# A change to a kernel

A Trainium2 kernel in raw Bass. Each change is traced through the code before it is run; then its result is given, and at the end why.

## The inputs

From the reference program:

~~~python
kernel_name = 'mk_cond_seq_d4_seqx_r4_57fb8c'
~~~

The reference program's inputs, by name, type and shape:

~~~text
x: float32 [2, 1024, 256]
cond_1024: float32 [2, 256]
L0_cond_Wm: float32 [256, 1536]
L0_cond_bm: float32 [1536]
L0_cond_Lam_re: float32 [64]
L0_cond_Lam_im: float32 [64]
L0_cond_B_re: float32 [64, 256]
L0_cond_B_im: float32 [64, 256]
L0_cond_C_re: float32 [256, 64]
L0_cond_C_im: float32 [256, 64]
L0_cond_D_diag: float32 [256]
L0_cond_log_step: float32 [64]
L0_cond_Wc: float32 [256, 512]
L0_cond_bc: float32 [512]
L0_cond_W1: float32 [256, 1024]
L0_cond_b1: float32 [1024]
L0_cond_W2: float32 [1024, 256]
L0_cond_b2: float32 [256]
L1_cond_norm1_w: float32 [256]
L1_cond_film1_w: float32 [256, 512]
L1_cond_film1_b: float32 [512]
L1_cond_q_w: float32 [256, 256]
L1_cond_q_b: float32 [256]
L1_cond_k_w: float32 [256, 256]
L1_cond_k_b: float32 [256]
L1_cond_v_w: float32 [256, 256]
L1_cond_v_b: float32 [256]
L1_cond_proj_w: float32 [256, 256]
L1_cond_proj_b: float32 [256]
L1_cond_norm2_w: float32 [256]
L1_cond_film2_w: float32 [256, 512]
L1_cond_film2_b: float32 [512]
L1_cond_mlp_w1: float32 [256, 1024]
L1_cond_mlp_b1: float32 [1024]
L1_cond_mlp_w2: float32 [1024, 256]
L1_cond_mlp_b2: float32 [256]
L2_cond_ln_g: float32 [256]
L2_cond_ln_b: float32 [256]
L2_cond_W1: float32 [256, 256]
L2_cond_b1: float32 [256]
L2_cond_W2: float32 [256, 8192]
L2_cond_b2: float32 [8192]
L3_cond_ln_g: float32 [256]
L3_cond_ln_b: float32 [256]
L3_cond_Wg: float32 [256, 256]
L3_cond_bg: float32 [256]
L3_cond_Wb: float32 [256, 256]
L3_cond_bb: float32 [256]
L3_cond_Wqkv: float32 [768, 256]
L3_cond_bqkv: float32 [768]
L3_cond_Wp: float32 [256, 256]
L3_cond_bp: float32 [256]
L3_cond_W1: float32 [1024, 256]
L3_cond_b1: float32 [1024]
L3_cond_W2: float32 [256, 1024]
L3_cond_b2: float32 [256]
~~~

## The kernel

This version passes the check below. Parts that the changes do not touch are left out, as marked.

~~~python
from contextlib import ExitStack
import numpy as np
import concourse.bass as bass
from concourse import mybir
F32 = mybir.dt.float32
BF16 = mybir.dt.bfloat16
F32R = mybir.dt.float32r
I32 = mybir.dt.int32
ALU = mybir.AluOpType
ACT = mybir.ActivationFunctionType
AX_X = mybir.AxisListType.X
P = 128
B, T, D = 2, 1024, 256
KB = D // P
NT = T // P
HALF = 512
NC = T // HALF
TPC = HALF // P
TWO = NT // 2
# ... lines 20 to 23 left out
GH = 4
NG = HEADS // GH
# ... lines 26 to 39 left out
UNIT = GH * TPC
NUNIT = B * NG * NC
NMAX = NUNIT * UNIT
NSTEP = NUNIT * NT
LEAD = UNIT + 10
# ... lines 45 to 67 left out
def mlps(layer, turn, between, after):
    order, ups = [(turn, 0)], 0
    for d in range(B * NTILE):
        more = list(between.get(d, []))
        while ups < min(B * NTILE, d + 1 + LAG + max(0, 2 - d % NF if d else 0)):
            order += more[:1] + [(f"u{layer}", ups)]
            more = more[1:]
            if ups == NTILE - 1:
                order.append((turn, 1))
# ... lines 77 to 82 left out
SCHED = [("nr", 0), ("nn", 0), ("gk", 0), ("ba", 0), ("n0", 0), ("sx", 1), ("bu", 0), ("gg", 0), ("sq", 1), ("cg", 0), ("as", 0), ("bu", 1), ("gr", 0), ("gg", 1),
         ("an", 0), ("nn", 1), ("ya", 0), ("n0", 1), ("ad", 0), ("gc", 0), ("cg", 1), ("y0", 0), ("yn", 0), ("ad", 1), ("bu", 2),
         ("ad", 2), ("ws", 0), ("bu", 3), ("yn", 1), ("gk", 1), ("lr", 0), ("bg", 0), ("ma", 0), ("ya", 1), ("lr", 1),
         ("y0", 1), ("mb", 0)]
FIRST = mlps(0, "m", {0: [None, ("ws", 1), ("yn", 2), ("yn", 3), None, ("lr", 2)], 4: [("lr", 3)], 6: [("gb", 0)],
                      8: [None, None, None, ("lr", 4)], 11: [("lr", 5)], 13: [("lr", 6)], 16: [None, None, None, ("lr", 7)]},
             {NTILE - 1: [("h0", 0)], B * NTILE - 6: [("wt", 0)], B * NTILE - 5: [("wh", 0)], B * NTILE - 4: [("wv", 0)],
              B * NTILE - 3: [("n1", 0)]})
SCHED += FIRST[1:] + [("h0", 1)]
SCHED += [("qk", 0), ("lb", 0), ("att", 0), ("az", 0), ("n1", 1), ("ao", 0), ("qk", 1), ("pr", 0), ("pn", 0),
          ("att", 1), ("ws", 2), ("az", 1)]
SECOND = mlps(1, "n2", {0: [None, ("pr", 1), ("pn", 1)]},
              {NTILE: [("x2", 0)], NTILE + 1: [("a1", 0)], NTILE + 2: [("g", 0)], NTILE + 3: [("a2", 0)], NTILE + 4: [("f2", 0)],
               NTILE + 5: [("fn", 0)], NTILE + 7: [("n3", 0), ("qk3", 0), ("qk3", 1)],
               NTILE + 8: [("qk3", 2), ("qk3", 3)]})
SCHED += SECOND[:1] + [("ws", 3), ("ao", 1)] + SECOND[1:]
SCHED = [x for x in SCHED if x]
SCHED += [("x2", 1), ("qk3", 4), ("a1", 1), ("g", 1), ("qk3", 5), ("mx", 0), ("qk3", 6), ("mx", 1), ("a2", 1), ("mx", 2), ("mx", 3),
          ("f2", 1), ("qk3", 7), ("mx", 4), ("v3", 0), ("mx", 5), ("v3", 1), ("fn", 1), ("mx", 6), ("v3", 2), ("mx", 7), ("v3", 3),
          ("mx", 8), ("n3", 1)]
EARLY = 9
def turn_step(m):
    return NT * m + (UNIT - LEAD) // 2 + 2
TURN = {turn_step(m): m for m in range(1, NUNIT)}
SOLO = turn_step(NUNIT - 1)
for j in range(QJOBS):
    SCHED += [("qk3", QJOBS + j), ("mx", EARLY)]
    EARLY += 1
    if EARLY == UNIT + 1:
        SCHED.append(("th", 0))
    if EARLY >= UNIT + 3 and ("tm", 0) not in SCHED:
        SCHED.append(("tm", 0))
# ... lines 115 to 120 stand in the diff
AFTER = {SOLO + 2 * j + i: [(("p3a", "p3")[i], j)] for j in range(TWO - 1) for i in range(2)}
AFTER[SOLO + TWO - 1] += [("st", 0), ("end", 0), ("ea", 0)]
AFTER[SOLO + TWO] += [("eb", 0)]
AFTER[SOLO + TWO + 1] += [("hd", NUNIT - 2)]
AFTER[SOLO + TWO + 2] = [("hx", NUNIT - 2), ("p3a", TWO - 1)]
AFTER[SOLO + TWO + 3] = [("p3", TWO - 1), ("st", 1), ("ea", 1), ("eb", 1)]
AFTER[SOLO + TWO + 4] = [("p3a", TWO), ("p3", TWO)]
AFTER[SOLO + TWO + 5] = [("p3a", TWO + 1), ("p3", TWO + 1), ("st", NC), ("ea", NC)]
assert max(AFTER) < NSTEP - 1 and SOLO + TWO > NT * (NUNIT - 1)
for n in range(NSTEP):
    SCHED += [("step", n)] + AFTER.get(n, [])
SCHED += [("p3k", 2 * TWO - 1), ("hd", NUNIT - 1), ("hx", NUNIT - 1), ("eb", NC)]
SCHED += [(part, TWO + j) for j in range(TWO // NC, TWO) for part in ("p3a", "p3")]
SCHED += [("st", NC + 1), ("end", 1), ("ea", NC + 1), ("eb", NC + 1)]
def turned(b, stage):
    return [(b, stage, h, k) for h in range(NC) for k in range(KB)]
def attention(stage):
    if stage == "att":
        jobs = [("v", 0), ("s", 0), ("s", 1)] + [("v", j) for j in range(1, TWO)]
        for t in range(NT - 1):
            jobs += [("t", t)] + [("s", t + 2)] * (t + 2 < NT) + [("o", t - 2)] * (t >= 2)
            jobs += [(("hs", "hn")[t], 0)] if t < 2 else []
        return jobs
    return [("o", NT - 3), ("t", NT - 1)] if stage == "az" else [("o", NT - 2), ("o", NT - 1)]
def y0_tiles(stage):
    return range(TWO // NC) if stage == "ya" else range(TWO // NC, TWO)
def act_jobs(stage, b):
    if stage in ("n0", "m", "n1", "n2", "x2", "n3"):
        return turned(b, stage)
    if stage in ("ma", "mb"):
# ... lines 151 to 162 left out
    if stage in ("att", "az", "ao"):
        jobs = []
        for kind, x in attention(stage):
            jobs += {"s": [], "v": [(b, "v1", x)], "t": [(b, "p", x, i) for i in range(2)], "o": [(b, "o", x)]}.get(kind, [])
        return jobs
    if stage == "g":
        return [(b, "g", j) for j in range(P // GCOL)]
    if stage == "qk3":
# ... lines 171 to 173 left out
        return [(b, "qk3", side, c, k)]
# ... lines 175 to 179 left out
    if stage == "f2":
        return [(b, "f2", j) for j in range(TWO)]
# ... lines 182 to 184 left out
def dve_jobs(stage, b):
# ... lines 186 to 188 left out
    if stage == "p3a":
        return [(b // TWO, "p3", b % TWO)]
    if stage in ("hd", "hx"):
# ... lines 192 to 197 left out
def max_jobs(stage, n):
    if stage == "mx":
        return [("max", n)]
    if stage == "step":
        return [("max", LEAD + 2 * n + i) for i in range(2) if LEAD + 2 * n + i < NMAX]
    return []
def number(jobs_of):
    jobs = [j for stage, b in SCHED for j in jobs_of(stage, b)]
    return {j: n for n, j in enumerate(jobs)}
def order(*stages):
    return {x: n for n, x in enumerate(x for x in SCHED if x[0] in stages)}
def evacuations(jobs):
    seen, out = [0, 0], []
    for _, tag, *_ in jobs:
        by_dve = int(tag in ("ad", "gc", "wt", "wv", "q", "k", "v1", "p", "o", "qk3", "v3", "f2"))
        seen[by_dve] += 1
        out.append((by_dve, seen[by_dve]))
    return out
def build(nc, I, out):
    AJ, DJ, SJ, MJ = number(act_jobs), number(dve_jobs), number(split_jobs), number(max_jobs)
    AE = evacuations(AJ)
    NORM = order("n0", "y0", "h0", "pr", "f2", "end")
    BY_DVE = {x: n for n, x in enumerate(x for x in NORM if x != ("n0", 1))}
    PRE = order("y0", "h0", "pr", "f2")
    NORMED = order("h0", "pr", "f2")
    halves_done = [("nn", b, h) for tag, b in SCHED if tag == "nn" for h in range(NC)]
    halves_done += [("yn", *divmod(part, NC)) for tag, part in SCHED if tag == "yn"]
    FIRSTN_HALF = {x: n + 1 for n, x in enumerate(halves_done)}
    ctx = ExitStack()
    with ctx:
        def sb(name, shape, dt=F32):
            return ctx.enter_context(nc.sbuf_tensor(name, shape, dt))
# ... lines 230 to 238 left out
        with ExitStack() as rounded:
# ... lines 240 to 247 left out
            PARTS = [at(f"PARTS{u}", o, [P, 2, 2, HALF]) for u, o in enumerate((XN0, WA0))]
# ... lines 249 to 251 left out
            NMT = at("NMT", C20, [NPART * UNIT, P])
            ONES = at("ONES", C20 + NPART * P, [P, 32])
            VR = at("VR", R0, [P, 2, NT * D])
            QLR = at("QLR", R0 + 6144, [P, KB * T])
            QKR = at("QKR", R0 + 8192, [P, 2, KB * T])
            KLR = at("KLR", R0 + 12288, [P, KB * T])
            PTR = at("PTR", R0 + 14336, [P, 2, NTURN, T])
        XT = sb("XT", [P, B, KB, T])
        W12 = sb("W12", [P, 2, KB * FF])
        R = sb("R", [P, 20736])
        X = sb("X", [P, B, NT, D])
        XN = sb("XN", [P, B, NT, D])
        WA = sb("WA", [P, 4, KB, D])
        WQ3 = sb("WQ3", [P, 3, KB, D])
        WP3 = sb("WP3", [P, KB, D])
        C2 = sb("C2", [P, T])
        S2 = sb("S2", [P, T])
        BA = sb("BA", [P, 2, KB, P])
        CT = sb("CT", [P, 2, D])
        CG = sb("CG", [P, B, 2, D])
        DG = sb("DG", [P, B, KB, P])
        BC = sb("BC", [P, 6, D])
        GB = sb("GB", [P, B, 4, D])
        BG = sb("BG", [P, B, D])
        VEC = sb("VEC", [P, NVC])
        PAR = sb("PAR", [P, B, NPAR * KB])
        LA = sb("LA", [P, B, 2, KB, RANK])
        LB = sb("LB", [P, B, 2, D])
        ident = sb("ident", [P, P])
        ST = sb("ST", [P, B, NT, 6])
        MV = sb("MV", [P, B, NT, 2])
# ... lines 283 to 289 stand in the diff
        SM = sb("SM", [P, B, NT])
        RSM = sb("RSM", [P, B, NT])
        RVEC = sb("RVEC", [P, 1])
        SG = sb("SG", [P, 2])
        TM = sb("TM", [P, 28])
        TI = sb("TI", [P, 1], I32)
        CTX = sb("CTX", [P, KB, GCOL])
        ADC = sb("ADC", [P, KB, B])
        ADS = sb("ADS", [P, 10])
        COLB = sb("COLB", [P, NCB, B])
        NB = sb("NB", [P, B, NT])
        HIDC = sb("HIDC", [P, KB, GCOL])
        LAB = sb("LAB", [P, 2, KB, RANK])
        COLR = sb("COLR", [P, NCB, B])
        NMX = sb("NMX", [P, 2, NC, UNIT])
        NMC = sb("NMC", [P, UNIT])
        RC = sb("RC", [P, UNIT])
        UO = sb("UO", [P, HALF])
        TG = sb("TG", [P, HALF])
        def flat(a):
            return a.rearrange("p t d -> p (t d)")
        WAF = WA[:, :, :, :].rearrange("p a k d -> p (a k d)")
        WQF = WQ3[:, :, :, :].rearrange("p a k d -> p (a k d)")
        WH = [[a[:, w * KB * FF:(w + 1) * KB * FF] for w in range(2)] for a in (WHR0, WHR0)]
        WL = [WLR[:, w * KB * FF:(w + 1) * KB * FF] for w in range(2)]
        XS = XSR[:, :].rearrange("p (c s k q) -> p c s k q", c=NC, s=2, k=KB)
        HS = HSR[:, :].rearrange("p (s f q) -> p s f q", s=2, f=NF)
        FT = [[R[:, o + n * HALF:o + (n + 1) * HALF] for n in range(NRING)] for o in (14592, 12288)]
        FT[0][2] = R[:, 16128:16128 + HALF]
        WC = R[:, 0:KB * NCOND].rearrange("p (k n) -> p k n", k=KB)
# ... lines 320 to 340 left out
        QT, KT = ([a.rearrange("p (k t) -> p k t", k=KB) for a in (QKR[:, n, :], low[:, :])]
                  for n, low in enumerate((QLR, KLR)))
# ... lines 343 to 345 left out
        WQKV = [[a.rearrange("p (k n) -> p k n", k=KB), WAR[:, w]]
                for w, a in enumerate((C2R[:, KB * D:T], S2R[:, KB * D:T], C2R[:, 0:KB * D]))]
# ... lines 348 to 358 left out
        RS, RSR = C2[:, HALF:HALF + UNIT], C2[:, HALF + UNIT:HALF + 2 * UNIT]
# ... lines 360 to 368 left out
        RECD = nc.dram_tensor("row_reciprocals", [GH, HALF], F32, kind="Internal").ap()
# ... lines 370 to 454 left out
        s_nmh = sem("negmax_high_ready")
        s_nml = sem("negmax_low_ready")
# ... lines 457 to 464 left out
        s_sumin = sem("row_sums_spread")
        s_recip = sem("reciprocals_ready")
        s_recout = sem("reciprocals_stored")
# ... lines 468 to 482 left out
        def qk3_job(j):
            return act_jobs("qk3", j)[0]
        def store_parts(e, j):
            b, _, side, c, k = qk3_job(j)
# ... lines 487 to 498 left out
        def run(engine_stages):
            for stage, b in SCHED:
# ... lines 501 to 504 left out
        def _(sp):
# ... lines 506 to 525 left out
            for i, name in enumerate(("gate_a", "gate_ff")):
# ... lines 527 to 602 left out
            def store(jobs):
                for j in jobs:
# ... lines 605 to 608 left out
            sp.wait_ge(s_ones, 1)
            ones_rows(0)
            sp.wait_ge(s_dfull, DJ[(1, "w21", NT - 1)] + 1)
            stack(NG // KB)
            store(range(QJOBS // KB, QJOBS))
            ones_rows(1)
            stack(NSLOT)
            ones_rows(2)
            for m in range(NUNIT):
                gg, c = divmod(m, NC)
                if m:
                    sp.wait_ge(s_nmt, m)
                else:
                    evacuated(sp, 0, "tm")
                for jj in range(JJ):
                    for s in range(NPART):
                        r = s * UNIT + jj * NROW * TPC
                        sp.dma_start(QS[KSTK + s:P:HROW, slot(gg), jj, c * HALF:(c + 1) * HALF].bitcast(F32),
                                     NMT[r:r + NROW * TPC, :].bitcast(F32)).then_inc(s_nmrow[m % 4], 16)
                if c == 0 and gg >= 1 and gg + 2 < B * NG:
                    stack(gg + 3)
            done = [(b, c * TPC, TPC) for b in range(B) for c in range(NC)]
            done = done[:-1] + [(B - 1, NT - TPC, TPC // 2), (B - 1, NT - TPC // 2, TPC // 2)]
            for i, (b, t, n) in enumerate(done):
                sp.wait_ge(s_fin, i + 1)
                sp.dma_start(out[b, t * P:(t + n) * P, :].rearrange("(t p) d -> p t d", p=P), XN[:, b, t:t + n, :]
                             ).then_inc(s_out, 16)
            sp.wait_ge(s_out, 16 * len(done))
        @block.gpsimd
        def _(po):
# ... lines 639 to 645 stand in the diff
                             pattern=[[-1, P]], channel_multiplier=1).then_inc(s_const, 1)
            po.wait_ge(s_tin, 16)
            for b in range(B):
                for k in range(KB):
                    i = po.tensor_copy(CTXB[:, b, k, :], CTX[:, k, b:b + 1].to_broadcast([P, P]))
            i.then_inc(s_ctxb, 1)
            cnt = [0]
            def link(i):
                cnt[0] += 1
                i.then_inc(s_gstep, 1)
                po.wait_ge(s_gstep, cnt[0])
            def tm(n):
                return TM[:, n:n + 1]
            E0, E1, E2, ROUND = 8, 9, 13, 1.5 * 2.0 ** 23
            po.wait_ge(s_rowin, 1)
            link(po.tensor_scalar(tm(E0), tm(1), -87.0, 88.0, ALU.max, ALU.min))
            link(po.tensor_scalar(tm(E1), tm(E0), 1.4426950408889634, ROUND, ALU.mult, ALU.add))
            link(po.tensor_scalar(tm(E1), tm(E1), -ROUND, None, ALU.add))
            link(po.tensor_scalar(tm(E0), tm(E1), -0.693359375, tm(E0), ALU.mult, ALU.add))
            link(po.tensor_scalar(tm(E0), tm(E1), 2.12194440e-4, tm(E0), ALU.mult, ALU.add))
            link(po.tensor_scalar(tm(E2), tm(E0), 1 / 5040, 1 / 720, ALU.mult, ALU.add))
            for q in (1 / 120, 1 / 24, 1 / 6, 0.5, 1.0, 1.0):
                link(po.tensor_scalar(tm(E2), tm(E2), tm(E0), q, ALU.mult, ALU.add))
            link(po.tensor_scalar(tm(E1), tm(E1), 127.0, 2.0 ** 23, ALU.add, ALU.mult))
            link(po.tensor_copy(TI[:, :], tm(E1)))
            link(po.tensor_tensor(RVEC[:, :], tm(E2), TI[:, :].bitcast(F32), ALU.mult))
            po.sem_inc(s_decay, 1)
            def rstd(stage, b, eps, rms=False):
                for h in range(NC):
                    po.wait_ge(s_stats, BY_DVE[(stage, b)] * NC + h + 1)
# ... lines 676 to 683 left out
                    po.tensor_tensor(RST[:, b, t], ve_, MHALF[:, t], ALU.pow).then_inc(s_rstd, 1)
# ... lines 685 to 697 left out
            def first_rstd(stage, b):
                for h in range(NC):
# ... lines 700 to 703 left out
                    link(po.tensor_tensor(RST[:, b, t], VE[:, b, t], MHALF[:, t], ALU.pow))
# ... lines 705 to 710 left out
            def first_squares(b):
                for h in range(NC):
# ... lines 713 to 716 left out
                    link(po.tensor_tensor(RST[:, b, t], VE[:, b, t], MHALF[:, t], ALU.pow))
                    po.tensor_tensor(NB[:, b, t], NB[:, b, t], RST[:, b, t], ALU.mult).then_inc(s_rstd, 1)
            def ada_rstd(_):
# ... lines 720 to 722 left out
                po.tensor_tensor(ADS[0:B, 9:10], ADS[0:B, 8:9], MHALF[0:B, 0:1], ALU.pow).then_inc(s_ada_rs, 1)
            def gated_bias(_):
# ... lines 725 to 729 left out
            def last_norm_rows(_):
                po.wait_ge(s_ginl, 32)
                evacuated(po, 1, "gk")
                for b in range(B):
                    both = GB[:, b, 2:4, :].rearrange("p s d -> p (s d)")
                    link(po.tensor_tensor(both, both, BROW[:, 2 * D:4 * D], ALU.add))
                    link(po.tensor_tensor(CTXB[:, b].rearrange("p k m -> p (k m)"), GB[:, b, S3, :], LN3[:, D:2 * D], ALU.mult))
                    po.tensor_tensor(GB[:, b, S3, :], GB[:, b, S3, :], LN3[:, 0:D], ALU.mult)
                    link(po.tensor_tensor(GB[:, b, B3, :], GB[:, b, B3, :], CTXB[:, b].rearrange("p k m -> p (k m)"), ALU.add))
                po.sem_inc(s_last, 1)
            def normed(stage, eps, rms=False):
                return lambda b: rstd(stage, b, eps, rms)
            def att(b):
                po.wait_ge(s_rowbias, 1)
                for t in range(NT):
                    po.wait_ge(s_max1, b * NT + t // 2 + 1)
                    prebias(b, t, BC[:, BP, :])
            def bu(part):
                b, c = divmod(part, NC)
                po.wait_ge(s_z, part + 1)
                q = slice(c * HALF, (c + 1) * HALF)
                po.tensor_tensor(ZB[b][2][:, q], ZB[b][0][:, q], S2[:, q], ALU.mult).then_inc(s_zs, 1)
            def x2(b):
                if b == 0:
                    po.wait_ge(s_gstep, cnt[0])
                    po.memset(ONES[:, :].bitcast(F32), 1.0).then_inc(s_ones, 1)
                    return
                po.wait_ge(s_dfull, DJ[(1, "w21", NT - 1)] + 1)
                for a in range(B):
                    po.memset(VP[a][:, :, :, HD:2 * HD], 0.0).then_inc(s_vp, 1)
                    po.wait_ge(s_vp, 2 * a + 1)
                    po.memset(VP[a][:, :, :, HD:HD + 1], float(D) ** 0.5).then_inc(s_vp, 1)
            def qk3(j):
# ... lines 763 to 772 stand in the diff
                po.wait_ge(s_uo, m + 1)
                uo = UOS[m % 2]
# ... lines 775 to 782 stand in the diff
                for j in range(GH):
                    po.dma_start(SUMS[32 * j:32 * j + 32, :], RECD[j].partition_broadcast(32)).then_inc(s_recin, 16)
                if m >= 1:
                    heads_out_stored(po, m - 1)
# ... lines 787 to 794 stand in the diff
                                 ).then_inc(s_hin[b][c], 16)
            def step(n):
                m, kt = divmod(n, NT)
                if n == 0:
                    for b in range(B):
# ... lines 800 to 813 stand in the diff
            act.activation(TRIG, ARG, ACT.Sin).then_inc(s_trig, 1)
            def hidden_rows(i):
                if i == 1:
                    act.wait_ge(s_hid, 1)
                    act.activation(TR[3], TR[2], ACT.Gelu).then_inc(s_gelu, 1)
            act.wait_ge(s_cbf, 1)
            act.activation(COLB[:, :, :].rearrange("p n b -> p (n b)"), PD[:, 2, 0:NCB * B], ACT.Copy).then_inc(s_cbe, 1)
            seen = [0]
            def bank(*job):
                n = AJ[job]
                while AE[seen[0]][0]:
                    seen[0] += 1
                assert n == seen[0], (job, n, seen)
                seen[0] += 1
                act.wait_ge(s_afull, n + 1)
                return PA[:, n % 4, :]
            def full_bank(*job):
                n = AJ[job]
                act.wait_ge(s_afull, n + 1)
                return PA[:, n % 4, :]
            def half_normalised(b, h):
                for t in range(h * TPC, (h + 1) * TPC):
                    i = act.activation(XN[:, b, t, :], X[:, b, t, :], ACT.Identity, bias=NB[:, b, t:t + 1],
                                       scale=RST[:, b, t:t + 1])
                i.then_inc(s_xn0, 1)
            def first_normalise(b):
                for h in range(NC):
                    act.wait_ge(s_rstd, NORM[("n0", b)] * NC + h + 1)
                    half_normalised(b, h)
            def first_rows(_):
# ... lines 844 to 943 left out
            def qk3(j):
# ... lines 945 to 950 left out
                def f(b):
                    act.activation(Y8[:, s, :], bank(b, tag)[:, 0:QTOK], ACT.Copy).then_inc(s_aev, 1)
                return f
            def g(b):
                for j in range(P // GCOL):
                    act.activation(GT[:, :, j * QTOK:(j + 1) * QTOK], bank(b, "g", j).rearrange("p (k t) -> p k t", k=KB),
                                   ACT.Gelu).then_inc(s_aev, 1)
            def max_high(m):
                act.wait_ge(s_nmc, m + 1)
                act.activation(NMP[:, 0:UNIT], NMC[:, :], ACT.Copy).then_inc(s_nmh, 1)
            def first_max_turned(m):
                act.activation(NMT[:, :], bank(m, "tm")[0:NPART * UNIT, 0:P], ACT.Copy).then_inc(s_aev, 1)
            def max_turned(n):
                m = TURN[n]
                act.wait_ge(s_nmf, m)
                nmrow_in(act, m - 1)
                act.activation(NMT[:, :], PA[0:NPART * UNIT, (n * GH) % NEB, 0:P], ACT.Copy).then_inc(s_nmt, 1)
            def copy_heads_out(m):
                act.wait_ge(s_pv, (m + 1) * NT)
                if m >= 2:
                    act.wait_ge(s_hn, m - 1)
                act.activation(UOS[m % 2], PA[:, 3, :], ACT.Copy).then_inc(s_uo, 1)
            def step(n):
                m, kt = divmod(n, NT)
                if n == 0:
                    act.wait_ge(s_afull, AJ[(1, "f2", TWO - 1)] + 1)
                if n >= 2:
                    act.wait_ge(s_pv, n - 1)
                for j in range(GH):
                    if j == 3 and kt == 0 and m >= 1:
# ... lines 981 to 988 stand in the diff
                if n == NSTEP - 1:
                    copy_heads_out(NUNIT - 1)
            run({"ws": high_weights, "nr": first_rows, "nn": first_normalise, "sx": first_sums, "yn": second_normalise, "gg": gate_rows("gg", 0),
                 "gk": gate_rows("gk", 2), "gr": grouped_rows, "ba": state_maps, "lr": lr, "ad": hidden_rows, "n0": modulated("n0", PU),
                 "ma": modulated_tile("ma", PM, 0), "mb": modulated_tile("mb", PM, 0), "m": modulated_tile("m", PM, 0), "n1": modulated("n1", P1),
                 "n2": modulated_tile("n2", P2, 1), "n3": modulated("n3", P3),
                 "u0": hidden("u0", ACT.Gelu_apprx_tanh, "b1", 0), "u1": hidden("u1", ACT.Gelu, "mb1", 1),
                 "qk": qk, "att": att("att"), "az": att("az"), "x2": copied("x2", lambda b: X2T[b]), "a1": rank_rows("a1", 0), "a2": rank_rows("a2", 1),
                 "g": g, "qk3": qk3, "th": max_high, "tm": first_max_turned, "step": step})
            assert all(by_dve for by_dve, _ in AE[seen[0]:])
        @block.tensor
        def _(pe):
            def row_columns(o, row):
                for k in range(KB):
                    m = pe.transpose(o[:, k * B:(k + 1) * B], row[:, k * P:(k + 1) * P], ident[0:B, 0:B])
                return m
            def cond_rows(o, g_):
                for k in range(KB):
                    for j, name in enumerate(GROUPS[g_]):
                        m = pe.matmul(o[GCOL * j:GCOL * (j + 1), :], CTX[:, k, :],
                                      WC[:, k, CW[name] * P:CW[name] * P + HALF], start=(k == 0), stop=(k == KB - 1))
                return m
            def cond_columns(o, g_):
                n = GCOL * len(GROUPS[g_])
                for i in range(HALF // P):
                    m = pe.transpose(o[:, i * n:(i + 1) * n], GR[g_][0:n, i * P:(i + 1) * P], ident[0:n, 0:n])
                return m
            def repeated_row(o, b, name, n):
                for k in range(KB):
                    m = pe.matmul(o, CTXB[:, b, k, :], WC[:, k, CW[name] * P:CW[name] * P + n], start=(k == 0), stop=(k == KB - 1))
# ... lines 1019 to 1027 left out
            def first_columns(_):
# ... lines 1029 to 1073 left out
            def bank(kind, jobs, seen, ps, ev, job, rows_):
                n = jobs[job]
# ... lines 1076 to 1147 left out
            def up(stage, layer, src):
                parts = [a.rearrange("p (k n) -> p k n", k=KB) for a in (WH[layer][0], WL[0])]
                def f(part):
                    pe.wait_ge(s_wh, 2 * layer + 1)
                    for b, tag, c, f_ in act_jobs(stage, part):
# ... lines 1153 to 1155 left out
                        for n, (k, w, x) in enumerate(terms):
# ... lines 1157 to 1209 left out
            def qk(b):
                pe.wait_ge(s_whalf, 2)
                terms = [(k, w, x) for k in range(KB) for w, x in TERMS]
                for name, weights in zip("qk", WQKV):
                    for c in range(NC):
                        pe.wait_ge(s_half1, (b * NC + c + 1) * KB)
                        for k in range(KB):
                            o = abank(b, name, c, k)
                            for n, (i, w, x) in enumerate(terms):
# ... lines 1219 to 1222 left out
            def scores(b, t):
# ... lines 1224 to 1228 left out
                for c in range(NC):
                    for n, (k, q, x) in enumerate(terms):
# ... lines 1231 to 1233 left out
            def values(b, j):
# ... lines 1235 to 1238 left out
                for u in range(2):
                    t = 2 * j + u
                    for n, (k, w, x) in enumerate(terms):
# ... lines 1242 to 1252 left out
            def times_v1(b, t):
# ... lines 1254 to 1256 left out
                terms = [(kt, x, v) for kt in range(NT) for x, v in TERMS]
                for n, (kt, x, v) in enumerate(terms):
                    m = pe.matmul(o[:, 0:D], PTR[:, x, t % NTURN, kt * P:(kt + 1) * P], V[v][:, kt, :],
# ... lines 1260 to 1287 left out
            def g(b):
# ... lines 1289 to 1291 left out
                for k in range(KB):
                    for j, o in enumerate(banks):
# ... lines 1294 to 1298 left out
            def f2(b):
                evacuated(pe, b, "a2")
                banks = [abank(b, "f2", j) for j in range(TWO)]
                for u in range(2):
                    for j, o in enumerate(banks):
# ... lines 1304 to 1308 left out
            def qk3(j):
# ... lines 1310 to 1328 left out
            def maxpass(n):
                m, r = divmod(n, UNIT)
                gg, c = divmod(m, NC)
                jj, r = divmod(r, UNIT // JJ)
# ... lines 1333 to 1336 left out
                if n % (NC * UNIT) == 0:
# ... lines 1338 to 1344 left out
            def p3_ahead(part):
                b, j = divmod(part, TWO)
                n = DJ[(b, "p3", j)]
# ... lines 1348 to 1353 left out
            def turn_max(m, o):
                pe.wait_ge(s_nml, m + 1)
                return pe.transpose(o[0:NPART * UNIT, 0:P], NMP[:, :].bitcast(F32), ident[:, :])
            def first_turn(m):
                turn_max(m, abank(m, "tm")).then_inc(s_afull, 1)
            def turn_in_step(n):
                e = n * GH
                pe.wait_ge(s_exp3, e + 1)
                turn_max(TURN[n], PA[:, e % NEB, :]).then_inc(s_nmf, 1)
            def energy(step, j):
                m, kt = divmod(step, NT)
                gg, c = divmod(m, NC)
                jj, h = divmod(j, NROW)
                e = step * GH + j
                rows = slice(h * HROW, h * HROW + KFULL)
                if j == 3 and step in TURN:
                    pe.wait_ge(s_nmt, TURN[step])
                if e >= NEB:
                    pe.wait_ge(s_exp3, e - NEB + 1)
                pe.matmul(PA[:, e % NEB, :], KS[rows, slot(gg), jj, kt * P:(kt + 1) * P],
                          QS[rows, slot(gg), jj, c * HALF:(c + 1) * HALF], start=True, stop=True).then_inc(s_efull, 1)
            def times_v(step):
                m, kt = divmod(step, NT)
                gg, c = divmod(m, NC)
                b, g_ = divmod(gg, NG)
                pe.wait_ge(s_exp3, (step + 1) * GH)
                if kt == 0 and m >= 1:
                    pe.wait_ge(s_uo, m)
                for j in range(GH):
                    i = pe.matmul(PA[32 * j:32 * j + 32, 3, :], VP[b][:, kt, g_ * GH + j, :], PB[:, step % 2, j, :],
                                  start=(kt == 0), stop=(kt == NT - 1))
                i.then_inc(s_pv, 1)
            def step(n):
                m, kt = divmod(n, NT)
# ... lines 1388 to 1396 left out
                if n in TURN:
# ... lines 1398 to 1401 left out
                more = [x for tag, x in max_jobs("step", n) if tag == "max"]
                for x in more[:1]:
                    maxpass(x)
                if n + 1 < NSTEP:
                    if kt == NT - 1:
# ... lines 1407 to 1418 left out
            def heads_turned(m):
                pe.wait_ge(s_uo, m + 1)
                o = dbank(m, "hd")
# ... lines 1422 to 1424 left out
            def heads_back(m):
                pe.wait_ge(s_og, m - NUNIT + 3)
                o = dbank(m, "hx")
# ... lines 1428 to 1438 left out
            def p3_first(part):
                b, j = divmod(part, TWO)
                c = j // (TWO // NC)
                if b:
                    heads_out_stored(pe, (B * NG - 2) * NC + c)
                    pe.wait_ge(s_dev, DJ[(NUNIT - NC + c, "hx")] + 1)
                else:
                    heads_out_stored(pe, (NG - 1) * NC + c)
                held.append(dbank(b, "p3", j))
                p3_half(held[-1], b, j, 0)
            def p3(part):
                b, j = divmod(part, TWO)
                p3_half(held[-1], b, j, 1).then_inc(s_dfull, 1)
            run({"n0": turn("n0", lambda b: XN[:, b], "n0"), "ad": hidden_rows, "lr": lr, "bu": bu, "ya": y0("ya"), "y0": y0("y0"),
# ... lines 1453 to 1458 left out
                 "a2": down("a2", lambda b: GT, 1, gelu_ready), "f2": f2,
                 "n3": turn("n3", lambda b: XN[:, b], "f2"), "qk3": qk3, "v3": v3, "mx": maxpass, "tm": first_turn,
                 "step": step, "hd": heads_turned, "hx": heads_back, "p3k": p3_ahead, "p3a": p3_first, "p3": p3})
            assert sa[0] == len(AJ) and sd[0] == len(DJ)
        @block.vector
        def _(ve):
# ... lines 1465 to 1523 left out
            def normalise(stage, b, mean):
                for h in range(NC):
                    ve.wait_ge(s_rstd, NORM[(stage, b)] * NC + h + 1)
                    for t in range(h * TPC, (h + 1) * TPC):
                        if mean:
                            i = ve.tensor_scalar(XN[:, b, t, :], X[:, b, t, :], MV[:, b, t, 0:1], RST[:, b, t:t + 1],
                                                 ALU.subtract, ALU.mult)
# ... lines 1531 to 1533 left out
            def cond_columns(o, g_):
                turned_ = o[:, 0:HALF // P * GCOL * len(GROUPS[g_])].rearrange("p (i j c) -> p j i c", i=HALF // P, c=GCOL)
                for j, name in enumerate(GROUPS[g_]):
# ... lines 1537 to 1557 left out
            ve.scalar_tensor_tensor(tm(FI), tm(NI), lam_re, tm(A3), ALU.mult, ALU.subtract)
            l0(ve.reciprocal(tm(DEN), tm(DEN)))
# ... lines 1560 to 1570 left out
            ve.scalar_tensor_tensor(BX[:, 3, :], BX[:, 1, :], tm(UU), BX[:, 3, :], ALU.mult, ALU.subtract).then_inc(s_bx, 1)
            def table_level(i):
# ... lines 1573 to 1577 left out
                ve.scalar_tensor_tensor(C2[:, q], C2[:, a], cos, T1[:, a], ALU.mult, ALU.subtract)
# ... lines 1579 to 1617 left out
            def ada_stats(_):
# ... lines 1619 to 1621 left out
            def ada_normalise(_):
                ve.wait_ge(s_ada_rs, 2)
                l0(ve.tensor_scalar(TR[1], TR[0], ADS[0:B, 6:7], ADS[0:B, 9:10], ALU.subtract, ALU.mult))
# ... lines 1625 to 1655 left out
            def lb(_):
# ... lines 1657 to 1684 left out
            def low_weights(n):
                layer, w = divmod(n, 2)
                ve.wait_ge(s_whigh, n + 1)
                ve.tensor_tensor(WL[w], W12[:, w], WH[layer][w], ALU.subtract).then_inc(s_wh, 1)
            def split(stage):
                def f(part):
                    for job in split_jobs(stage, part):
# ... lines 1692 to 1705 left out
                        ve.tensor_tensor(lo, src, hi, ALU.subtract).then_inc(s_split, 1)
                return f
            def d0(part):
                for b, _, t in dve_jobs("d0", part):
# ... lines 1710 to 1717 left out
            def d1(part):
                for b, _, t in dve_jobs("d1", part):
# ... lines 1720 to 1725 left out
            def other_stats(b, _):
                if b == 0:
                    stats(B - 1, lambda h: None, [NC - 1])
            def other_normalise(b, _):
# ... lines 1730 to 1739 left out
            def wv(b):
# ... lines 1741 to 1743 left out
                ve.tensor_tensor(low, o, high.bitcast(F32), ALU.subtract).then_inc(s_aevd, 1)
# ... lines 1745 to 1749 left out
            def weight_halves(_):
                ve.wait_ge(s_wain, 32)
                for w in range(2):
                    high, low = WQKV[w]
                    link(ve.tensor_copy(high, WA[:, w]))
                    ve.tensor_tensor(low, WA[:, w], high.bitcast(F32), ALU.subtract).then_inc(s_whalf, 1)
            def tile_halves(b):
                for _, tag, h, k in turned(b, "n1"):
# ... lines 1758 to 1761 left out
                    ve.tensor_tensor(low, tile, high.bitcast(F32), ALU.subtract).then_inc(s_half1, 1)
# ... lines 1763 to 1767 left out
            def qk(b):
                for i, (name, dst) in enumerate((("q", QT), ("k", KT))):
                    for c in range(NC):
                        for k in range(KB):
# ... lines 1772 to 1774 left out
                            ve.scalar_tensor_tensor(low, bank_of(b, name, c, k), VEC[:, bias:bias + 1], high.bitcast(F32),
                                                    ALU.add, ALU.subtract).then_inc(s_aevd, 1)
            def values(b, j):
# ... lines 1778 to 1780 left out
                ve.tensor_tensor(V[1][:, two(j), :], o, V[0][:, two(j), :].bitcast(F32), ALU.subtract).then_inc(s_aevd, 1)
            def probs_low(b, t):
                for s in range(2):
                    high, low = (PTR[:, x, t % NTURN, s * HALF:(s + 1) * HALF] for x in range(2))
                    ve.wait_ge(s_ph, (b * NT + t) * 2 + s + 1)
                    ve.tensor_tensor(low, bank_of(b, "p", t, s), high.bitcast(F32), ALU.subtract).then_inc(s_aevd, 1)
            def weighted_values(b, t):
                ve.wait_ge(s_exp1, b * NT + t + 1)
                link(ve.reciprocal(RSM[:, b, t:t + 1], SM[:, b, t:t + 1]))
# ... lines 1790 to 1801 left out
            def f2(b):
                for j in range(TWO):
                    n = AJ[(b, "f2", j)]
# ... lines 1805 to 1807 left out
                stats(b, lambda h: evacuated(ve, b, "f2", 2 * h + 1))
            def qk3(j):
                b, tag, side, c, k = qk3_job(j)
                n = AJ[(b, tag, side, c, k)]
                high, low = parts(j)[:, 0], parts(j)[:, 1]
                bias = VC[("q3_b", "k3_b")[side]] + k
                ve.wait_ge(s_hi, j + 1)
                ve.scalar_tensor_tensor(low, PA[:, n % 4, :], VEC[:, bias:bias + 1], high.bitcast(F32), ALU.add,
                                        ALU.subtract).then_inc(s_aevd, 1)
            def v3(j):
                b, j = divmod(j, TWO)
                n = AJ[(b, "v3", j)]
                if b == 0 and j == 0:
                    ve.wait_ge(s_dfull, DJ[(1, "w21", NT - 1)] + 1)
                ve.wait_ge(s_afull, n + 1)
                for u in range(2):
                    i = ve.tensor_tensor(VP[b][:, 2 * j + u, :, 0:HD],
                                         PA[:, n % 4, u * D:(u + 1) * D].rearrange("p (h d) -> p h d", h=HEADS),
                                         BC[:, BV3, :].rearrange("p (h d) -> p h d", h=HEADS), ALU.add)
                i.then_inc(s_aevd, 1)
            def pair_bank(*job):
                n = MJ[job]
                ve.wait_ge(s_mfull, n + 1)
                return n % 2 * 2
            def reduce_max(n):
                m, r = divmod(n, UNIT)
                jj, r = divmod(r, UNIT // JJ)
                t, kc = divmod(r, NC)
                o = pair_bank("max", n)
                out = NMX[:, m % 2, kc, jj * NROW * TPC + t:(jj + 1) * NROW * TPC:TPC]
# ... lines 1838 to 1849 stand in the diff
                if m == NUNIT - 1:
                    ve.wait_ge(s_dfull, DJ[(m - 1, "hx")] + 1)
                ve.tensor_tensor(
                    OG[:, :, P - GH * HD:].rearrange("p t (h d) -> p t h d", h=GH),
                    o.rearrange("p (t h c) -> p t h c", t=TPC, h=GH)[:, :, :, 0:HD],
                    RC[:, :].rearrange("p (t h) -> p t h", t=TPC).unsqueeze(3).to_broadcast([P, TPC, GH, HD]),
                    ALU.mult).then_inc(s_og, 1)
                ve.wait_ge(s_og, m - NUNIT + 3)
                ve.sem_inc(s_dev, 1)
            def heads_back(m):
                c = m % NC
                rows = slice(P - GH * HD, P)
                ve.tensor_copy(XT[rows, B - 1, KB - 1, c * HALF:(c + 1) * HALF], bank(m, "hx")[rows, :]).then_inc(s_dev, 1)
            def p3(part):
                b, j = divmod(part, TWO)
                add_bank(b, "p3", j, ("f2", b))
            def last_stats(part):
                b, h = divmod(part, NC)
                ve.wait_ge(s_dev, DJ[(b, "p3", 2 * h + 1)] + 1)
                stats(b, lambda h: None, [h])
            def end_scaled(part):
                b, h = divmod(part, NC)
                tiles = range(h * TPC, (h + 1) * TPC)
                ve.wait_ge(s_stats, BY_DVE[("end", b)] * NC + h + 1)
                for t in tiles:
                    i = ve.scalar_tensor_tensor(XN[:, b, t, :], X[:, b, t, :], MV[:, b, t, 0:1], GB[:, b, S3, :],
                                                ALU.subtract, ALU.mult)
                link(i)
                x = X[:, b, h * TPC:(h + 1) * TPC, :]
                link(ve.tensor_tensor(x, x, GB[:, b, B3, :].unsqueeze(1).to_broadcast([P, TPC, D]), ALU.add))
            def end_sum(part):
                b, h = divmod(part, NC)
                ve.wait_ge(s_rstd, NORM[("end", b)] * NC + h + 1)
                for t in range(h * TPC, (h + 1) * TPC):
                    i = ve.scalar_tensor_tensor(XN[:, b, t, :], XN[:, b, t, :], RST[:, b, t:t + 1], X[:, b, t, :],
                                                ALU.mult, ALU.add)
                    if part == B * NC - 1 and t == NT - TPC // 2 - 1:
                        i.then_inc(s_fin, 1)
                i.then_inc(s_fin, 1)
            run({"ws": low_weights, "pn": lambda b: normalise("pr", b, False),
                  "cg": gated_maps, "as": ada_stats, "an": ada_normalise, "ad": hidden_rows, "gc": grouped_columns, "bu": bu,
                 "ya": y0("ya"), "y0": y0("y0"), "ma": split("ma"), "mb": split("mb"), "m": split("m"), "n2": split("n2"), "u0": split("u0"),
# ... lines 1892 to 1898 stand in the diff
    from concourse.bass_utils import run_bass_kernel_spmd as _run
    g = {k: np.asarray(v) for k, v in inputs.items()}
    def blocks(a):
        return a.reshape(-1, P).T
    def twice(a, b):
        return np.concatenate([a, b], axis=0)
    def kpn(w):
        return w.reshape(KB, P, -1).transpose(1, 0, 2)
    t = g["cond_1024"]
    wq3 = g["L3_cond_Wqkv"].reshape(D, 3, D)
    bq3 = g["L3_cond_bqkv"].reshape(D, 3)
    w2 = g["L2_cond_W2"].reshape(D, 4, D, RANK)
    b2 = g["L2_cond_b2"].reshape(4, D, RANK)
    l2_w2 = np.concatenate([w2[:, 0].reshape(D, -1), w2[:, 2].reshape(D, -1),
                            w2[:, 1].transpose(0, 2, 1).reshape(D, -1), w2[:, 3].transpose(0, 2, 1).reshape(D, -1)], axis=1)
    l2_b2 = np.concatenate([b2[0].reshape(-1), b2[2].reshape(-1), b2[1].T.reshape(-1), b2[3].T.reshape(-1)])
    col = lambda n: np.concatenate([g[n], g[n]])[:, None]
    arrays = {
        "x": g["x"], "t": t, "tT": t.T.reshape(KB, P, B).transpose(1, 0, 2),
        "lnrow": np.stack([g["L2_cond_ln_g"], g["L2_cond_ln_b"], g["L2_cond_b1"], g["L3_cond_ln_g"], g["L3_cond_ln_b"]]),
        "vec": np.concatenate(
            [blocks(g[n]) for n in ("L1_cond_norm1_w", "L1_cond_norm2_w", "L3_cond_ln_g", "L3_cond_ln_b", "L1_cond_q_b",
                                    "L1_cond_k_b")] + [blocks(bq3[:, 0]), blocks(bq3[:, 1])]
            + [blocks(g[n]) for n in ("L0_cond_D_diag", "L0_cond_b1", "L1_cond_mlp_b1")]
            + [col(n) for n in ("L0_cond_Lam_re", "L0_cond_Lam_im", "L0_cond_log_step")], axis=1),
        "wcond": np.concatenate([g["L0_cond_Wm"], g["L0_cond_Wc"], g["L1_cond_film1_w"], g["L1_cond_film2_w"],
                                 g["L3_cond_Wg"].T, g["L3_cond_Wb"].T], axis=1),
        "bcond": np.concatenate([g["L0_cond_bm"], g["L0_cond_bc"], g["L1_cond_film1_b"], g["L1_cond_film2_b"],
                                 g["L3_cond_bg"], g["L3_cond_bb"]]),
        "l2_w1": g["L2_cond_W1"], "l2_w2": l2_w2, "l2_b2": l2_b2,
# ... lines 1929 to 1946 left out
~~~

## The check

Each version is built for the chip and then run in the instruction-level simulator with its race detector on. The run must end, and the outputs must be finite and agree with the reference within bounds. A version can fail by a data race, a semaphore race, a deadlock, NaN or inf, wrong values, a read of memory that it has not written, or a refusal by the build. The simulator fills memory that was never written with NaN and refuses most reads of bytes that still belong to an earlier tile.

## Change 1, to the kernel above

~~~diff
--- before.py
+++ after.py
@@ -115,6 +115,8 @@
     elif j % 2 and j < QJOBS - 1:
         SCHED.append(("mx", EARLY))
         EARLY += 1
+        if EARLY == UNIT + 2:
+            SCHED.append(("tl", 0))
 assert ("tm", 0) in SCHED
 SCHED += weave([("v3", TWO + j) for j in range(TWO)], [("mx", EARLY + j) for j in range(TWO)])
 SCHED += [("mx", n) for n in range(EARLY + TWO, LEAD)]
@@ -283,7 +285,6 @@
         VE = sb("VE", [P, B, NT])
         RST = sb("RST", [P, B, NT])
         MHALF = sb("MHALF", [P, NT])
-        MONE = sb("MONE", [P, UNIT])
         NMP = sb("NMP", [P, NPART * UNIT], F32R)
         NM = sb("NM", [P, NT])
         NMS = sb("NMS", [P, B, NT])
@@ -639,7 +640,6 @@
             po.memset(CTX[:, :, :], 0.0).then_inc(s_ctxz, 1)
             po.memset(ident[:, :], 0.0).then_inc(s_const, 1)
             po.memset(MHALF[:, :], -0.5).then_inc(s_const, 1)
-            po.memset(MONE[:, :], -1.0)
             po.memset(HIDC[:, :, :], 0.0).then_inc(s_hidz, 1)
             po.wait_ge(s_const, 2)
             po.affine_select(out=ident[:, :], in_=ident[:, :], compare_op=ALU.not_equal, fill=1.0, base=0,
@@ -763,10 +763,6 @@
                 if j >= QJOBS:
                     evacuated(po, *qk3_job(j))
                     store_parts(po, j)
-            def max_low(m):
-                po.wait_ge(s_nmh, m + 1)
-                po.tensor_tensor(NMP[:, UNIT:].bitcast(F32), NMC[:, :], NMP[:, 0:UNIT].bitcast(F32), ALU.subtract
-                                 ).then_inc(s_nml, 1)
             def heads_out(m):
                 gg, c = divmod(m, NC)
                 b, g = divmod(gg, NG)
@@ -775,8 +771,6 @@
                 po.dma_start(SUMD, uo[HD:P:32, :]).then_inc(s_sumout, 16)
                 po.wait_ge(s_sumout, 16 * (m + 1))
                 po.dma_start(RS, SUMD.rearrange("j (a x) -> (j a) x", x=UNIT)).then_inc(s_sumin, 16)
-                po.wait_ge(s_sumin, 16 * (m + 1))
-                po.tensor_tensor(RSR, RS, MONE[:, :], ALU.pow).then_inc(s_recip, 1)
                 po.wait_ge(s_recip, m + 1)
                 po.dma_start(RECD.rearrange("j (a x) -> (j a) x", x=UNIT), RSR).then_inc(s_recout, 16)
                 po.wait_ge(s_recout, 16 * (m + 1))
@@ -787,8 +781,6 @@
                 po.wait_ge(s_recin, 16 * GH * (m + 1))
                 po.tensor_tensor(HN, uo, SUMS, ALU.mult).then_inc(s_hn, 1)
                 po.wait_ge(s_hn, m + 1)
-                if m + 2 < NUNIT:
-                    max_low(m + 2)
                 for j in range(GH):
                     k, r = divmod((g * GH + j) * HD, P)
                     po.dma_start(XT[r:r + HD, b, k, c * HALF:(c + 1) * HALF], HN[32 * j:32 * j + HD, :]
@@ -800,14 +792,12 @@
                         po.wait_ge(s_xn, (NORMED[("f2", b)] + 1) * NC)
                         for t in range(NT):
                             prebias(b, t, BC[:, BP3, :])
-                        if b == 0:
-                            max_low(1)
                 if kt == 0 and 1 <= m < NUNIT - 1:
                     heads_out(m - 1)
             run({"nn": lambda b: None if b else first_rstd("n0", b), "sx": first_sums, "sq": first_squares, "bg": gated_bias, "as": ada_rstd, "gb": last_norm_rows, "bu": bu, "y0": lambda b: first_rstd("y0", b),
                  "d0": prebias_in_mlp(0, lambda b: BG[:, b, :]), "h0": normed("h0", 1e-6, rms=True), "att": att,
                  "pr": normed("pr", 1e-6, rms=True), "d1": prebias_in_mlp(1, lambda b: BC[:, MB2, :]), "x2": x2,
-                 "f2": normed("f2", 1e-5), "qk3": qk3, "tm": max_low, "step": step, "end": normed("end", 1e-5)})
+                 "f2": normed("f2", 1e-5), "qk3": qk3, "step": step, "end": normed("end", 1e-5)})
         @block.scalar
         def _(act):
             act.wait_ge(s_ang, 1)
@@ -981,8 +971,8 @@
                         copy_heads_out(m - 1)
                     if j == 3 and n in TURN:
                         max_turned(n)
-                    if j == 3 and n + 1 in TURN:
-                        max_high(TURN[n + 1])
+                    if j == 3 and n + 2 in TURN:
+                        max_high(TURN[n + 2])
                     e = n * GH + j
                     act.wait_ge(s_efull, e + 1)
                     act.activation(PB[:, n % 2, j, :], PA[:, e % NEB, :], ACT.Exp).then_inc(s_exp3, 1)
@@ -1838,12 +1828,26 @@
                 ve.tensor_reduce(out, PD[:, o:o + NROW, :], axis=AX_X, op=ALU.max, negate=True).then_inc(s_mred, 1)
                 if n % UNIT == UNIT - 1:
                     ve.wait_ge(s_mred, MJ[("max", n)] + 1)
-                    if m:
-                        ve.wait_ge(s_nml, m)
                     ve.tensor_tensor(NMC[:, :], NMX[:, m % 2, 0, :], NMX[:, m % 2, 1, :], ALU.min).then_inc(s_nmc, 1)
+            def max_low(m):
+                ve.wait_ge(s_nmh, m + 1)
+                ve.tensor_tensor(NMP[:, UNIT:], NMC[:, :], NMP[:, 0:UNIT].bitcast(F32), ALU.subtract).then_inc(s_nml, 1)
+            def row_reciprocals(m):
+                ve.wait_ge(s_sumin, 16 * (m + 1))
+                if m >= 1:
+                    ve.wait_ge(s_recout, 16 * m)
+                ve.reciprocal(RSR, RS).then_inc(s_recip, 1)
             def step(n):
-                for _, x in max_jobs("step", n):
+                m, kt = divmod(n, NT)
+                jobs = [x for _, x in max_jobs("step", n)]
+                for x in jobs[:1]:
                     reduce_max(x)
+                if n + 1 in TURN:
+                    max_low(TURN[n + 1])
+                for x in jobs[1:]:
+                    reduce_max(x)
+                if kt == 5 and 1 <= m < NUNIT - 1:
+                    row_reciprocals(m - 1)
             def heads_turned(m):
                 o = bank(m, "hd")
                 link(ve.reciprocal(RC[:, :], o.rearrange("p (n c) -> p n c", c=32)[:, :, HD]))
@@ -1892,7 +1896,7 @@
                  "u1": split("u1"), "d0": d0, "h0": h0, "lb": lb, "wt": wt, "wh": weight_halves, "wv": wv, "n1": tile_halves, "qk": qk, "att": att("att"), "az": att("az"),
                  "ao": att("ao"), "pr": pr, "d1": d1,
                  "f2": f2, "fn": lambda b: normalise("f2", b, True), "qk3": qk3, "v3": v3, "mx": reduce_max,
-                 "step": step, "hd": heads_turned, "hx": heads_back, "p3": p3, "st": last_stats, "ea": end_scaled, "eb": end_sum})
+                 "tl": max_low, "step": step, "hd": heads_turned, "hx": heads_back, "p3": p3, "st": last_stats, "ea": end_scaled, "eb": end_sum})
             assert sd[0] == len(DJ)
 def kernel(**inputs):
     import concourse.bacc as _bacc
~~~

### Trace

**1. The diff, hunk by hunk.**
- SCHED: `("tl", 0)` is appended after a second `mx`, when `EARLY == UNIT + 2`.
- `MONE` and its memset are removed.
- Pool `max_low` is removed, with its calls in `heads_out`, in `step` and as `"tm"`.
- Pool loses `po.wait_ge(s_sumin, ...)` and the `pow` into `RSR`. It keeps the `s_recip` wait.
- ACT `max_high` moves from `n + 1 in TURN` to `n + 2 in TURN`.
- DVE loses the wait on `s_nml` before writing `NMC`. It gains `max_low` (NMP, `s_nmh`, `s_nml`) and `row_reciprocals` (RS, RSR, `s_sumin`, `s_recout`, `s_recip`), and `step` is reordered.

**2. Constants.** VP is cleared over `HD:2*HD` and its output has 32 rows per head, which fits HD = 16, HEADS = 16 and NG = 4. TPC = 4, UNIT = 16, NUNIT = 16, NMAX = 256, NSTEP = 128 and LEAD = 26. `turn_step(m)` = 8m + (-10)//2 + 2 = 8m - 3, so TURN holds 5, 13, ..., 117.

**3. Does `tl` appear, once, in the right place?** EARLY starts at 9. The loop with `elif j % 2 and j < QJOBS - 1` is run with QJOBS = 8 (b, side, c, k give eight jobs per batch).
- j=0: mx9. j=1: mx10, mx11. j=2: mx12. j=3: mx13, mx14. j=4: mx15, EARLY = 16.
- j=5: mx16 makes EARLY 17, so `th` is appended. The `elif` then appends mx17, EARLY is 18, and `tl` is appended.
- j=6: mx18 makes EARLY 19, so `tm` is appended.

The order is mx15 (unit 0's NMC, `s_nmc` = 1), th, tl, tm. ACT `max_high(0)` needs `s_nmc` 1, DVE `max_low(0)` needs `s_nmh` 1, and PE `turn_max(0)` needs `s_nml` 1. The chain runs forward. The tails of `act_jobs`, `dve_jobs` and `run` are left out; nothing printed gives `tl` a job of its own.

**4. Main loop indices.** Job 16m+15 equals 27 + 2n, so unit m's NMC is written in DVE step 8m-6, as the second job. `max_high(m)` is in ACT step 8m-5 at j = 3. `max_low(m)` is in DVE step 8m-4 between the two reduces. PE `turn_in_step` is at 8m-3.
- m=1: steps 2, 3, 4, 5.
- m=8: steps 58, 59, 60, 61.
- m=15: steps 114, 115, 116, 117. At 116 the jobs would start at 258, so `jobs[:1]` is empty and only `max_low(15)` runs.

Every m from 1 to 15 gets one high and one low, and the counts reach m + 1.

**5. Can ACT step 8m-5 and DVE hold each other?** ACT stops at j = 3 until `s_nmc` is m + 1. That needs DVE step 8m-6, which needs PE's max passes of step 8m-6. PE could be stuck on the exponent that ACT withholds, e = 4(8m-5) + 3. Bank 3 of PA is the head output, which suggests NEB = 3. The first energy needing that exponent is e + 3, of step 8m-4, and PE issues energies at most one step ahead (`if n + 1 < NSTEP`), hence no earlier than PE step 8m-5. `times_v(8m-5)` also needs it, no earlier than that step. Where the second max pass stands inside PE's step is left out, but `more` belongs to that same step, before step 8m-5. No cycle shows.

DVE then stops in step 8m-4 until `s_nmh`, holding back reduce 16m+19. PE reaches the pass that reuses its bank pair, 16m+21, only in step 8m-3. ACT's step 8m-5 does not need that pass.

**6. Is NMC overwritten too early without `ve.wait_ge(s_nml, m)`?** Its readers are ACT `max_high(m-1)` and DVE `max_low(m-1)`. DVE executed `ve.wait_ge(s_nmh, m)` in step 8m-12, before step 8m-6, so ACT's read is complete. For m = 1 the same wait stands in `tl`, ahead of mx31. DVE's own earlier read precedes the write in program order. The `s_mred` wait just before the write belongs to a reduce issued later than that read, and the DVE page says the next op does not start until the pipe empties. The read in `max_low` of what DVE wrote is ordered by `s_nmc` to ACT and `s_nmh` back, so the visibility warning in the Trainium skill's VectorE page is met by a semaphore chain.

**7. Does NMP change under the transpose?** `max_high(m)` writes columns 0:16 in ACT step 8m-5. The transpose of m-1 is PE step 8m-11, and ACT waited `act.wait_ge(s_nmf, m)` in `max_turned` at that step. For m = 1, `first_max_turned` waits through `bank(m, "tm")`. DVE's write follows `s_nmh`, hence also follows the transpose. Columns 16:32 are disjoint from what ACT writes.

**8. Does the new rounding alter values?** `NMP[:, UNIT:]` is now written as F32R, where Pool wrote F32. The low part is NMC minus the high part. It is later copied into NMT, which is bitcast to F32 for the DMA and so appears to be F32R. Rounding earlier and transposing by an identity should leave the same numbers or a negligible difference. Both inputs are SBUF and start at partition 0.

**9. Reciprocals: counts.** `heads_out(m-1)` runs at Pool steps 8m for m = 1..14, units 0..13. `row_reciprocals(m-1)` runs at DVE steps 8m+5 for the same m: 13 for unit 0, 61 for unit 6, 117 for unit 13. `s_recip` reaches unit + 1 each time. Units 14 and 15 use `hd` and `ve.reciprocal(RC...)`.

**10. Does anything block there?** DVE at 8m+5 waits for `s_sumin`, whose DMA follows `s_uo` m from ACT step 8m, five steps earlier. Pool stands at `s_recip` meanwhile. The next consumer is `act.wait_ge(s_hn, m - 1)` in `copy_heads_out(m)`, at ACT step 8(m+1). It needs `heads_out(m-2)`, whose reciprocal is at DVE step 8(m-1)+5, eleven steps before. At 117 `row_reciprocals(13)` comes before the `p3` work of AFTER[117], and it depends on step 112.

**11. Are RS, RSR, SUMD and RECD still ordered?** DVE reads RS after the full 16·(m+1). Pool's next DMA into RS follows `po.wait_ge(s_recip, m + 1)`, so the read is complete. That wait also implies `s_sumin`, so SUMD is free. RSR is rewritten after `ve.wait_ge(s_recout, 16 * m)`, so the store has finished reading it. One DMA at a time uses each of these semaphores. RSR lies at C2[528:544], which held rounded q weights. DVE evacuated the `qk` banks after PE had read those weights, and the `s_uo` to `s_sumin` chain adds more order.

**12. Removed things.** The `MONE` memset carried no increment, so `s_const` stays at its counts. No printed line reads `MONE`, `tm` on Pool keeps no consumer, and `s_nml` is waited on only by PE. Pool's lost `s_nmh` waits covered `max_low` alone; `heads_out` still starts behind `s_uo`.

**13. Weighing.** No fault was found. The riskiest new access is DVE's write of NMC at step 8m-6 without the old `s_nml` wait; `ve.wait_ge(s_nmh, m + 1)` in the preceding unit's `max_low` closes it against ACT's read, and the `s_mred` wait just before the write against DVE's own. The remaining doubt is the unprinted order of PE's step and the stage filters. The forecast is that the version passes.

Verdict before the run: it passes the check (chance of passing: 89 in 100).

### Result

The version passed the check. It also gave the right result on a Trainium2 chip.

## Why change 1 passed

A near version deadlocked:

~~~text
DeadlockException: Deadlock detected!
simulate(): machine quiescent with 32 timeline(s) still parked — deadlock:
  core 0 I-10861: parked on SemWait { wait: SyncWait { sync_type: semaphore, id: 161, ant_name: Some("dve_bank_full"), wait_mode: sem_ge_imm, wait_value: Some(49), wait_reg: None }, receive_overhead_ns: 7 }
  core 0 I-2767: parked on SemWait { wait: SyncWait { sync_type: semaphore, id: 211, ant_name: Some("negmax_turned_full"), wait_mode: sem_ge_imm, wait_value: Some(15), wait_reg: None }, receive_overhead_ns: 4 }
[cut]
~~~

From that version to this one:

~~~diff
--- before.py
+++ after.py
@@ -1840,8 +1840,11 @@
             def step(n):
                 m, kt = divmod(n, NT)
-                for i, (_, x) in enumerate(max_jobs("step", n)):
+                jobs = [x for _, x in max_jobs("step", n)]
+                for x in jobs[:1]:
                     reduce_max(x)
-                    if i == 0 and n + 1 in TURN:
-                        max_low(TURN[n + 1])
+                if n + 1 in TURN:
+                    max_low(TURN[n + 1])
+                for x in jobs[1:]:
+                    reduce_max(x)
                 if kt == 5 and 1 <= m < NUNIT - 1:
                     row_reciprocals(m - 1)
~~~

The easiest place to break is the last turned unit. By the printed formulas, with HEADS = 16 inferred, `TURN` ends at step 117 for unit 15. So `max_low(15)` falls in DVE step 116, where `LEAD + 2 * n` = 26 + 232 = 258 is not below `NMAX` = 256 and `max_jobs` returns an empty list.

In the passing version `if n + 1 in TURN:` stands outside any loop over jobs. The low part is therefore written once for every unit and `s_nml` reaches 16.

The near version put the same call inside `for i, (_, x) in enumerate(max_jobs("step", n))`. At step 116 that body never runs, so `s_nml` stops at 15. In PE, `pe.wait_ge(s_nml, m + 1)` needs 16, the transpose never issues, and `s_nmf` stays at 14. The message shows I-2767 parked on `negmax_turned_full` >= 15, which is the wait in `max_turned` on ACT. I-10861, on `dve_bank_full` >= 49, is likely DVE waiting for a bank that the stuck PE never fills. The PE wait itself is not in the printed part.

The deciding rule comes from the code: one increment must be issued for each awaited count, including on steps with no max job.

The trace in hindsight. The forecast was right. Step 4 decided it: it found `jobs[:1]` empty at 116 and counted `max_low(15)` all the same.

Step 6, "the next op does not start until the pipe empties", is false as a general rule: the VectorE page adds that a next op which is not held starts earlier. The old read is closed without it: PE waits on `s_nml` before its later max passes, and DVE's `pair_bank` waits on those passes.

Recounted and sound: the `tl` position, steps 8m-6 to 8m-3, and the reciprocal steps 13, 61 and 117. Step 2 inferred HEADS and HD; step 5 guessed NEB = 3 and left PE's pass order open. The clean run settles those blocking doubts for this schedule.

To carry over. When a semaphore-raising call moves into a per-step function that also loops over jobs, check the steps whose job list is empty, above all the last ones, and count that every awaited value is still raised.
